# A change to a kernel

A Trainium2 kernel in raw Bass. Each change is traced through the code before it is run; then its result is given, and at the end why.

## The inputs

From the reference program:

~~~python
kernel_name = 'mk_flamingo_gated_d2_seqx_r4_0ba456'
~~~

The reference program's inputs, by name, type and shape:

~~~text
x: float32 [4, 512, 512]
ctx_512: float32 [4, 512, 128]
g_xattn: float32 [2]
g_ffn: float32 [2]
L0_xattn_Wq: float32 [128, 128]
L0_xattn_Wk: float32 [128, 128]
L0_xattn_gamma_raw: float32 []
L0_ffn_w_gate: float32 [2048, 512]
L0_ffn_w_up: float32 [2048, 512]
L0_ffn_w_down: float32 [512, 2048]
L1_xattn_Wc: float32 [512, 512]
L1_xattn_bc: float32 [512]
L1_ffn_gate_kernel: float32 [512, 8]
L1_ffn_w0_kernel: float32 [8, 512, 1024]
L1_ffn_w1_kernel: float32 [8, 512, 1024]
L1_ffn_wo_kernel: float32 [8, 1024, 512]
~~~

## The kernel

This version passes the check below. Parts that the changes do not touch are left out, as marked.

~~~python
from contextlib import ExitStack
import concourse.bass as bass
from concourse import mybir
P = 128
NB, S, D = 4, 512, 512
DC = 128
TPB = S // P
NT = NB * TPB
I = 2048
BLK = 32
# ... lines 11 to 17 stand in the diff
RING = 6
NCH = 12
CH = 1024
WSCALE = 64.0
EPS = 1e-5
DVE_TILES = 8
ACT_TILES = NT - DVE_TILES
QK_SCALE = float(HD) ** -0.5
SIM_SCALE = 1.0 / (float(DC // 4) ** 0.5 * 4)
# ... lines 27 to 31 left out
F32, BF16, F16 = mybir.dt.float32, mybir.dt.bfloat16, mybir.dt.float16
F8, I32, U32 = mybir.dt.float8e4, mybir.dt.int32, mybir.dt.uint32
AX = mybir.AxisListType.X
def beyond(step, n):
    return not isinstance(step, int) or step > n
def bass_flamingo(nc, x, ctx_512, g_xattn, g_ffn, Wq, Wk, gamma_raw, w_gate, w_up, w_down,
                  Wc, bc, gate_kernel, w0, w1, wo, out):
    with ExitStack() as stack:
        def sb(name, shape, dt):
            return stack.enter_context(nc.sbuf_tensor(name, shape, dt))
        def sem(name):
            return stack.enter_context(nc.semaphore(name))
        PS = stack.enter_context(nc.psum_tensor("PS", [P, 8 * 512], F32))
        bank = [PS[:, i * 512:(i + 1) * 512] for i in range(8)]
        X = sb("X", [P, NT * D], F32)
        C = sb("C", [P, NT * DC], F32)
        ident = sb("ident", [P, P], F32)
        ident_b = sb("ident_b", [P, P], BF16)
        ident_h = sb("ident_h", [P, P], F16)
# ... lines 51 to 53 left out
        stats = sb("stats", [P, NT * 6], F32)
# ... lines 55 to 57 left out
        rstd = sb("rstd", [P, NT], F32)
        nmr = sb("nmr", [P, NT], F32)
        R1 = sb("R1", [P, 16384], F32)
# ... lines 61 to 65 left out
        ln_stats = sem("ln_stats"); ln_pow = sem("ln_pow"); ln_ready = sem("ln_ready")
# ... lines 67 to 82 left out
        key, bit, cand, flip, cbits, keep, one = (ints(k) for k in range(7))
# ... lines 84 to 117 left out
        zt_sb = sem("zt_sb"); gu_ps = sem("gu_ps"); silu_sb = sem("silu_sb")
        inter_ready = sem("inter_ready")
        ib_ready = sem("ib_ready"); it_ps = sem("it_ps"); it_sb = sem("it_sb"); down_ps = sem("down_ps")
        down_half = sem("down_half")
        x2_done = sem("x2_done")
        WCT = R3[:, 0:2048]
        BC = R3[:, 2048:2560]
# ... lines 125 to 149 stand in the diff
        zeros = R2[:, 8192:8192 + D].bitcast(F16)
        upper = sb("upper", [P, P], F32)
        ones = sb("ones", [P, P], F32)
        ZHL = R1[:, 0:8192].bitcast(F16)
        GK = R2[:, 0:32]
        dz = [R2[:, 512 + 512 * n:1024 + 512 * n] for n in range(2)]
        dzt = [R2[:, 1536 + 512 * n:2048 + 512 * n] for n in range(2)]
# ... lines 157 to 162 left out
        WSL = [R2[:, 0:12288].bitcast(F16), R1[:, 0:12288].bitcast(F16)]
        ZT = [R1[:, 12288 + 1024 * n:13312 + 1024 * n].bitcast(F16) for n in range(2)]
        zin = [R1[:, 14336 + 1024 * n:15360 + 1024 * n].bitcast(F16) for n in range(2)]
        IH = R3[:, 0:1024].bitcast(F16)
        IL = R3[:, 1024:2048].bitcast(F16)
# ... lines 168 to 177 left out
        lg_ps = sem("lg_ps"); lg_sb = sem("lg_sb"); rstep = sem("rstep"); gap = sem("gap")
# ... lines 179 to 190 left out
        def count_from_one(engine, *sems):
            for s in sems:
                engine.sem_inc(s, 1)
        def sp_load(sp):
            sp.dma_start(C[:, :].rearrange("p (b t d) -> p b t d", b=NB, t=TPB),
# ... lines 196 to 204 left out
        def pool_consts(pool):
            nc.gpsimd.memset(ident[:], 0.0).then_inc(id0, 1)
# ... lines 207 to 211 left out
            nc.gpsimd.tensor_copy(ident_b[:], ident[:]).then_inc(id_ready, 1)
            nc.gpsimd.tensor_copy(ident_h[:], ident[:]).then_inc(id_ready, 1)
        def dve_moments(v, t):
            nc.vector.bn_stats(stats[:, bass.ds(t * 6, 6)], X[:, bass.ds(t * D, D)]).then_inc(ln_stats, 1)
        def ln_tiles(part):
            return slice(NT - 1, NT) if part else slice(0, NT - 1)
        def dve_ln_var(v, n, part):
            half, c, at = stats[:, :].rearrange("p (t k) -> p k t", k=6), ln_tiles(part), (2 * n + part) * 6
            v.wait_ge(ln_stats, n * NT + NT - 1 + part)
            nc.vector.tensor_tensor(lnt[:, 0, c], half[:, 1, c], half[:, 4, c], ALU.add).then_inc(ln_step, 1)
            nc.vector.tensor_tensor(lnt[:, 1, c], half[:, 1, c], half[:, 4, c], ALU.subtract).then_inc(ln_step, 1)
            nc.vector.tensor_tensor(lnt[:, 2, c], half[:, 2, c], half[:, 5, c], ALU.add).then_inc(ln_step, 1)
            v.wait_ge(ln_step, at + 3)
            nc.vector.tensor_tensor(lnt[:, 3, c], lnt[:, 1, c], lnt[:, 1, c], ALU.mult).then_inc(ln_step, 1)
            nc.vector.tensor_scalar(lnt[:, 4, c], lnt[:, 2, c], 1.0 / D, EPS, ALU.mult, ALU.add).then_inc(ln_step, 1)
            v.wait_ge(ln_step, at + 5)
            nc.vector.scalar_tensor_tensor(out=vare[:, c], in0=lnt[:, 3, c], scalar=0.25, in1=lnt[:, 4, c],
                                           op0=ALU.mult, op1=ALU.add).then_inc(ln_step, 1)
        def dve_ln_scale(v, n):
            dve_ln_var(v, n, 1)
            v.wait_ge(ln_pow, 2 * n + 2)
            nc.vector.scalar_tensor_tensor(out=nmr[:], in0=lnt[:, 0, :], scalar=-0.5, in1=rstd[:],
                                           op0=ALU.mult, op1=ALU.mult).then_inc(ln_ready, 1)
# ... lines 235 to 239 left out
        def pe_a(pe):
# ... lines 241 to 245 left out
            def turn(b):
                if b > 1:
                    pe.wait_ge(ht_sb, b - 1)
                for t in range(TPB):
                    mm = nc.tensor.transpose(bank[b % 2][:, t * P:(t + 1) * P],
                                             C[:, (b * TPB + t) * DC:(b * TPB + t + 1) * DC], ident[:])
                mm.then_inc(ht_ps, 1)
            def project(b):
                pe.wait_ge(ht_sb, b + 1)
                if b:
                    pe.wait_ge(qk_sb, b)
                nc.tensor.matmul(bank[2], WT[:, 0:128], HT[b % 2], start=True, stop=True)
                nc.tensor.matmul(bank[3], WT[:, 128:256], HT[b % 2], start=True, stop=True).then_inc(qk_ps, 1)
# ... lines 259 to 275 left out
            for b in range(NB):
                pe.wait_ge(a_ready, b * TPB + TPB)
                a = A[:, b * 2048:(b + 1) * 2048]
                for i in range(TPB):
                    to = bank[4 * (b % 2) + i]
# ... lines 281 to 287 left out
        def act_a(act):
# ... lines 289 to 303 left out
            def similarity(b):
                for tile in range(b * TPB, (b + 1) * TPB):
                    act.wait_ge(sim_ps, tile + 1)
                    nc.scalar.activation(SIM[:, tile * S:(tile + 1) * S], bank[4 + tile % TPB], ACT.Copy,
                                         scale=SIM_SCALE).then_inc(sim_sb, 1)
# ... lines 309 to 315 left out
        def act_search(act):
            act.wait_ge(sim_sb, NT)
            def search(n):
                act.wait_ge(cand_ready, n + 1)
                act.wait_ge(act_counts, n * ACT_TILES + 1)
                for t in range(DVE_TILES, NT):
                    nc.scalar.activation(junk[:, t * S:(t + 1) * S], SIM[:, t * S:(t + 1) * S], ACT.Sign,
                                         bias=cfloat[:, t:t + 1], scale=-1.0, accum_out=cnt[:, t:t + 1]).then_inc(act_counts, 1)
# ... lines 324 to 330 left out
        def dve_a(v):
# ... lines 332 to 349 left out
            def search(n, b):
# ... lines 351 to 360 left out
                for t in range(DVE_TILES):
                    nc.vector.tensor_scalar(junk[:, t * S:(t + 1) * S], SIM[:, t * S:(t + 1) * S],
                                            cfloat[:, t:t + 1], None, ALU.is_ge, ALU.add,
                                            accum_out=cnt[:, t:t + 1]).then_inc(dve_counts, 1)
# ... lines 365 to 384 left out
            for t in range(DVE_TILES, NT):
                nc.vector.tensor_scalar(junk[:, t * S:(t + 1) * S], SIM[:, t * S:(t + 1) * S],
                                        cfloat[:, t:t + 1], None, ALU.is_ge, ALU.add,
                                        accum_out=cnt[:, t:t + 1]).then_inc(dve_counts, 1)
# ... lines 389 to 405 left out
            for b in range(NB + 1):
# ... lines 407 to 411 left out
                for tile in range(b * TPB - TPB, b * TPB) if b else ():
                    if tile == NT - 1:
                        dve_ln_var(v, 1, 0)
                    xt = X[:, tile * D:(tile + 1) * D]
# ... lines 416 to 420 left out
        def pool_linear(pool):
            pool.wait_ge(coef_ready, 5)
            for t in range(NT):
                xt = X[:, t * D:(t + 1) * D]
# ... lines 425 to 427 left out
        def heads(ap):
            return ap.rearrange("p (h d) -> p h d", d=HD)
# ... lines 430 to 483 left out
        def dve_b_weights(v):
            n = UNIT // BLK
            def front(u, b, raw_u):
# ... lines 487 to 491 left out
                nc.vector.tensor_reduce(wam, blocks(raw_u), AX, ALU.max, apply_absolute_value=True).then_inc(wf_step, 1)
# ... lines 493 to 496 left out
                nc.vector.tensor_scalar(wsc[b], wpow, TINY, 0.25, ALU.max, ALU.mult).then_inc(wf_step, 1)
                w(3)
                nc.vector.reciprocal(wri[b], wsc[b]).then_inc(wri_ready, 1)
            def back(u, b):
# ... lines 501 to 507 left out
                nc.vector.tensor_scalar(wc, wc, 1.0, 1.5 * 2.0 ** 22, ALU.max, ALU.mult).then_inc(wq_step, 1)
                w(2)
                nc.vector.scalar_tensor_tensor(out=wy[b], in0=wy[b], scalar=6.0, in1=wc, op0=ALU.min,
                                               op1=ALU.add).then_inc(wq_step, 1)
                w(3)
                nc.vector.tensor_tensor(wy[b], wy[b], wc, ALU.subtract).then_inc(wq_step, 1)
# ... lines 514 to 516 left out
                nc.vector.scalar_tensor_tensor(out=blocks(wb), in0=blocks(wy[b]), scalar=-6.0, in1=spread(wsc[b], n),
                                               op0=ALU.max, op1=ALU.mult).then_inc(wb_ready, 1)
# ... lines 519 to 528 left out
            with v.Fori(2, 4) as m:
# ... lines 530 to 534 left out
            with v.Fori(4, 6) as m:
                front(2 * m, 0, R1[:, bass.ds((2 * m - 8) * UNIT, UNIT)])
                back(2 * m - 1, 1)
                front(2 * m + 1, 1, R1[:, bass.ds((2 * m - 7) * UNIT, UNIT)])
                back(2 * m, 0)
            back(11, 1)
        def pool_b_weights(pool):
            pool.wait_ge(c_in, 16)
            for u in range(12):
                if u > 8:
                    pool_keys(pool, u - 9)
                pool.wait_ge(wri_ready, u + 1)
                if u > 1:
                    pool.wait_ge(wb_ready, u - 1)
                raw_u = raw_unit(u) if u < 8 else R1[:, (u - 8) * UNIT:(u - 7) * UNIT]
# ... lines 550 to 555 stand in the diff
                for h in range(2):
                    pe.wait_ge(wtr_sb, 2 * u + 1)
                    for n in range(8):
                        mm = nc.tensor.transpose(bank[h].bitcast(BF16)[:, n * P:(n + 1) * P],
                                                 wb[:, cols(h, n):cols(h, n) + P], ident_b[:])
                    mm.then_inc(wtr_ps, 1)
            pe.wait_ge(id_ready, 2)
            with pe.Fori(0, 8) as u:
                turn(u, lambda h, n: (n % 4) * D + (2 * h + n // 4) * P)
            with pe.Fori(0, 4) as u:
                turn(u + 8, lambda h, n: (8 * h + n) * P)
                pe_keys(pe, u)
        def act_b_weights(act):
# ... lines 569 to 571 left out
            with act.Fori(0, 8) as u:
                for h in range(2):
                    act.wait_ge(wtr_ps, 2 * u + h + 1)
                    nc.scalar.copy(gu[:, 2 * h:2 * h + 2, bass.ds(u * 512, 512)],
                                   bank[h].bitcast(BF16).rearrange("p (k o) -> p k o", k=2)).then_inc(wtr_sb, 1)
            with act.Fori(0, 4) as u:
                act_key_parts(act, u)
                for h in range(2):
                    act.wait_ge(wtr_ps, 2 * u + h + 17)
                    nc.scalar.copy(dn[:, 8 * h:8 * h + 8, bass.ds(u * P, P)],
                                   bank[h].bitcast(BF16).rearrange("p (c o) -> p c o", c=8)).then_inc(wtr_sb, 1)
                act_keys(act, u)
        def quantize_act(v, src, n, dst, base, done):
            nb = n // BLK
            am, pw, sc, ri = bam[:, 0:nb], bpw[:, 0:nb], bsc[:, 0:nb], bri[:, 0:nb]
            nc.vector.tensor_reduce(am, blocks(src), AX, ALU.max, apply_absolute_value=True).then_inc(q_step, 1)
# ... lines 588 to 591 left out
            nc.vector.tensor_scalar(sc, pw, TINY, 16.0, ALU.max, ALU.mult).then_inc(q_step, 1)
            v.wait_ge(q_step, base + 3)
            nc.vector.reciprocal(ri, sc).then_inc(q_step, 1)
            v.drain()
            nc.vector.tensor_tensor(blocks(bf8[:, 0:n]), blocks(src), spread(ri, nb), ALU.mult,
# ... lines 597 to 600 left out
            nc.vector.tensor_tensor(blocks(dst), blocks(bq[:, 0:n]), spread(sc, nb), ALU.mult).then_inc(done, 1)
        def dve_b(v):
            def prep(i, base):
                v.wait_ge(z_ready, i + 1)
                if beyond(i, 0):
                    v.wait_ge(zt_ps, i)
                quantize_act(v, bz, D, bzb, base, zb_ready)
            def chain(i, half, base):
# ... lines 609 to 611 left out
                for n in range(2):
                    v.wait_ge(silu_sb, 2 * h + n + 1)
                    v.wait_ge(gu_ps, 4 * h + 2 * n + 2)
                    nc.vector.tensor_tensor(bin_[:, n * 512:(n + 1) * 512], bsg[:, n * 512:(n + 1) * 512],
                                            bank[2 + n], ALU.mult).then_inc(inter_ready, 1)
# ... lines 617 to 620 left out
            def finish(i):
                v.wait_ge(down_ps, i + 1)
                xt = X[:, bass.ds(i * D, D)]
                nc.vector.scalar_tensor_tensor(out=xt, in0=bank[5], scalar=tg[:, 2:3], in1=xt, op0=ALU.mult,
                                               op1=ALU.add).then_inc(x2_done, 1)
                v.wait_ge(x2_done, i + 1)
                nc.vector.bn_stats(stats[:, bass.ds(i * 6, 6)], xt).then_inc(ln_stats, 1)
            dve_ln_scale(v, 1)
            v.wait_ge(ln_ready, 2)
            def body(i, first=False, last=False):
                chain(i, 0, i * 18 + 12)
                v.wait_ge(ib_ready, i * 2 + 1)
                if not first:
                    finish(i - 1)
                chain(i, 1, i * 18 + 18)
                v.wait_ge(ib_ready, i * 2 + 2)
                if not last:
                    prep(i + 2, i * 18 + 24)
                    v.wait_ge(zb_ready, i + 3)
# ... lines 640 to 652 left out
        def pe_b(pe):
# ... lines 654 to 673 left out
            def turn(i, half):
                h = 2 * i + half
                pe.wait_ge(ib_ready, h + 1)
                if beyond(h, 0):
                    pe.wait_ge(it_sb, h)
                for c in range(8):
                    mm = nc.tensor.transpose(bank[4].bitcast(BF16)[:, c * P:(c + 1) * P],
                                             bib[:, c * P:(c + 1) * P], ident_b[:])
                mm.then_inc(it_ps, 1)
            def down(i, half):
# ... lines 684 to 690 left out
                mm.then_inc(down_ps if half else down_half, 1)
            def body(i, b, first=False):
                gate_up(i, b, 1, 0)
                if not first:
                    down(i - 1, 1)
                gate_up(i, b, 1, 1)
                turn(i, 0)
                zturn(i + 1)
                gate_up(i + 1, 1 - b, 0, 0)
                down(i, 0)
                gate_up(i + 1, 1 - b, 0, 1)
                turn(i, 1)
# ... lines 703 to 718 left out
        def act_b(act):
            def norm(i):
                if beyond(i, 0):
                    act.wait_ge(zb_ready, i)
                nc.scalar.activation(bz, X[:, bass.ds(i * D, D)], ACT.Identity, bias=nmr[:, bass.ds(i, 1)],
                                     scale=rstd[:, bass.ds(i, 1)]).then_inc(z_ready, 1)
            def zcopy(i, b):
# ... lines 726 to 728 left out
                nc.scalar.copy(bzt[b], bank[6].bitcast(BF16)[:, 0:512]).then_inc(zt_sb, 1)
            def silu(i, half):
                h = 2 * i + half
# ... lines 732 to 736 left out
            def icopy(i, half):
                h = 2 * i + half
                act.wait_ge(it_ps, h + 1)
                if half:
                    act.wait_ge(down_half, i + 1)
                elif beyond(i, 0):
                    act.wait_ge(down_ps, i)
                nc.scalar.copy(bit2, bank[4].bitcast(BF16)).then_inc(it_sb, 1)
            def body(i, b, last=False):
                if not last:
                    norm(i + 2)
                silu(i, 1)
                icopy(i, 0)
                zcopy(i + 1, 1 - b)
                silu(i + 1, 0)
                icopy(i, 1)
# ... lines 753 to 758 left out
            with act.Fori(0, NT // 2 - 2) as m:
# ... lines 760 to 762 left out
            body(NT - 2, 0, last=True)
            silu(NT - 1, 1)
            icopy(NT - 1, 0)
            act_projection(act)
            icopy(NT - 1, 1)
        def sp_c(sp):
# ... lines 769 to 847 stand in the diff
                act.wait_ge(cz_ready, i + 1)
# ... lines 849 to 950 stand in the diff
            def project(i):
                pe.wait_ge(ot_sb, i + 1)
                for k in range(4):
# ... lines 954 to 992 stand in the diff
            sp.wait_ge(zero_set, 1)
            sp.dma_start(XS[:, :].rearrange("(p r) n -> p r n", p=P),
                         zeros.unsqueeze(1).broadcast_to([P, NSLOT * SLOT // P, 2 * D])).then_inc(xs_zero, 16)
        def chunk_place(w, c):
            at = (c % 4) * 6 * CH + (c // 4) * 2 * CH
            return w[:, at:at + CH], w[:, at + CH:at + 2 * CH]
        def act_cut(act, s, n, c):
            act.wait_ge(wraw_in[c % RING], s * 32 + (c // RING) * 16 + 16)
            nc.scalar.activation(chunk_place(WSL[n], c)[0], raw[c % RING], ACT.Copy, scale=WSCALE).then_inc(cut_hi, 1)
        def dve_cut(v, s, n, c):
            hi, lo = chunk_place(WSL[n], c)
            v.wait_ge(cut_hi, s * NCH + c + 1)
            nc.vector.scalar_tensor_tensor(out=lo, in0=raw[c % RING], scalar=WSCALE, in1=hi, op0=ALU.mult,
                                           op1=ALU.subtract).then_inc(cut_lo, 1)
# ... lines 1007 to 1014 left out
        def pool_route_tables(pool):
            pool.wait_ge(dhi, NT)
            pool.wait_ge(lg_sb, 2)
# ... lines 1018 to 1026 left out
        def dve_route(v):
            dve_ln_scale(v, 3)
            v.wait_ge(ln_ready, 4)
            def prep(i, b):
                if beyond(i, 1):
                    v.wait_ge(dzt_ps, i - 1)
                    v.wait_ge(dlo, i - 1)
                    v.wait_ge(dhi, i - 1)
                nc.vector.tensor_scalar(dz[b], X[:, bass.ds(i * D, D)], rstd[:, bass.ds(i, 1)], nmr[:, bass.ds(i, 1)],
                                        ALU.mult, ALU.add).then_inc(dz_ready, 1)
            def low(i, b):
                v.wait_ge(dhi, i + 1)
                v.wait_ge(dz_ready, i + 1)
                nc.vector.tensor_tensor(ZHL[:, bass.ds(i * 1024 + 512, 512)], dz[b], ZHL[:, bass.ds(i * 1024, 512)],
                                        ALU.subtract).then_inc(dlo, 1)
            def logits(i, b):
                v.wait_ge(lg_ps, i + 2)
                nc.vector.tensor_copy(LG[:, bass.ds(i * NE, NE)], bank[2 + b][:, 0:NE]).then_inc(lg_sb, 1)
# ... lines 1045 to 1069 left out
            v.wait_ge(lg_sb, NT + 1)
# ... lines 1071 to 1120 left out
        def act_route(act):
# ... lines 1122 to 1124 left out
            def high(i, b):
                act.wait_ge(dz_ready, i + 1)
                nc.scalar.copy(ZHL[:, bass.ds(i * 1024, 512)], dz[b]).then_inc(dhi, 1)
# ... lines 1128 to 1142 left out
        def pe_route(pe):
            pe.wait_ge(gk_in, 16)
            def turn(i, b):
                pe.wait_ge(dz_ready, i + 1)
                if beyond(i, 1):
                    pe.wait_ge(dzt_sb, i - 1)
                for k in range(4):
                    mm = nc.tensor.transpose(bank[b][:, k * P:(k + 1) * P], dz[b][:, k * P:(k + 1) * P], ident[:])
                mm.then_inc(dzt_ps, 1)
# ... lines 1152 to 1179 left out
        def sp_slots(sp):
# ... lines 1181 to 1213 left out
            def turn(s, n):
                e = expert_of(s)
                for c in range(6):
                    load(e, s, c)
                store(s - 2, n)
                sp.wait_ge(slz_ps, s - 1)
                rows(s, n)
                for c in range(6, NCH):
                    load(e, s, c)
# ... lines 1223 to 1228 left out
        def pe_slots(pe):
            def zturn(s, n):
# ... lines 1231 to 1233 left out
                for hl in range(2):
                    for k in range(4):
                        for t in range(2):
                            at = t * 1024 + hl * 512 + k * P
# ... lines 1238 to 1240 left out
            def hidden(s, n, j):
# ... lines 1242 to 1248 left out
                for m in range(2):
                    c = 2 * j + m
                    for g in range(2):
                        for k in range(4):
                            for pw, pz in ((0, 0), (0, 1), (1, 0)):
                                at = k * 6 * CH + g * 2 * CH + pw * CH + c * P
# ... lines 1255 to 1259 left out
            def down(s, n, j):
# ... lines 1261 to 1266 left out
                for m in range(2):
                    c = 2 * j + m
                    for t in range(2):
                        for src, pw in ((IH, 0), (IL, 0), (IH, 1)):
                            at = (c // 2) * 6 * CH + 4 * CH + pw * CH + (c % 2) * D
# ... lines 1272 to 1275 left out
            def body(s, n, last):
                hidden(s, n, 1)
                down(s, n, 0)
                if not last:
                    zturn(s + 1, 1 - n)
                hidden(s, n, 2)
                down(s, n, 1)
                hidden(s, n, 3)
                down(s, n, 2)
                if not last:
                    hidden(s + 1, 1 - n, 0)
                down(s, n, 3)
# ... lines 1288 to 1298 left out
        def act_slots(act):
# ... lines 1300 to 1307 left out
            def pair(s, j, cut=None):
# ... lines 1309 to 1312 left out
                nc.scalar.activation(two(SL[b]), two(PS[:, 1024 * b:1024 * b + 1024])[:, :, 0:SLOT], ACT.Silu,
                                     scale=1.0 / WSCALE).then_inc(sl_sb, 1)
# ... lines 1315 to 1326 left out
            def body(s, n, left):
                for j in range(1, 4):
                    pair(s, j, (s + 1, 1 - n) if left else None)
                    if left and j == 2:
                        zcopy(s + 1, 1 - n)
                out_copy(s, n)
                if left:
                    pair(s + 1, 0, (s + 2, n) if left > 1 else None)
# ... lines 1335 to 1345 left out
        def dve_slots(v):
# ... lines 1347 to 1351 left out
            def pair(s, j, cut=None):
# ... lines 1353 to 1365 left out
                nc.vector.tensor_tensor(IL[:, 512 * j:512 * j + 512], IT[b], IH[:, 512 * j:512 * j + 512],
                                        ALU.subtract).then_inc(il_sb, 1)
# ... lines 1368 to 1375 left out
            def body(s, n, left):
                for j in range(1, 4):
                    pair(s, j, (s + 1, 1 - n) if left else None)
                    if left and j == 2:
                        zcopy(s + 1, 1 - n)
                out_copy(s, n)
                if left:
                    pair(s + 1, 0, (s + 2, n) if left > 1 else None)
# ... lines 1384 to 1395 left out
        def pool_gather(pool):
            pool.wait_ge(y_out[0], (NSLOT + 1) // 2 * 16)
            pool.wait_ge(y_out[1], NSLOT // 2 * 16)
            for t in range(NT):
                for k in range(2):
                    nc.gpsimd.indirect_dma_start(
                        out=R1[:, (2 * t + k) * D:(2 * t + k + 1) * D], out_offset=None, in_=YS[:, :],
                        in_offset=bass.IndirectOffsetOnAxis(ap=posi[:, k * NT + t:k * NT + t + 1], axis=0)
                    ).then_inc(gathered[t], 16)
        def dve_combine(v):
            for t in range(NT):
                xt = X[:, t * D:(t + 1) * D]
                v.wait_ge(gathered[t], 32)
                nc.vector.scalar_tensor_tensor(out=xt, in0=R1[:, 2 * t * D:(2 * t + 1) * D], scalar=wts[:, 0, t:t + 1],
                                               in1=xt, op0=ALU.mult, op1=ALU.add).then_inc(half_added, 1)
                v.wait_ge(half_added, t + 1)
                nc.vector.scalar_tensor_tensor(out=xt, in0=R1[:, (2 * t + 1) * D:(2 * t + 2) * D],
                                               scalar=wts[:, 1, t:t + 1], in1=xt, op0=ALU.mult,
                                               op1=ALU.add).then_inc(x4_done, 1)
        @block.sync
        def _(sp):
# ... lines 1417 to 1422 left out
            for b in range(NB):
                sp.wait_ge(x4_done, (b + 1) * TPB)
                sp.dma_start(out[b].rearrange("(t p) d -> p t d", p=P),
                             X[:, b * TPB * D:(b + 1) * TPB * D].rearrange("p (t d) -> p t d", t=TPB)).then_inc(stored, 16)
# ... lines 1427 to 1441 left out
        def _(act):
            count_from_one(act, act_counts, kt_sb, wtr_sb)
            act_a(act)
            act_search(act)
            act_b_weights(act)
            act_b(act)
            act_c(act)
            act_route(act)
# ... lines 1450 to 1456 stand in the diff
            pe_c(pe)
            pe_route(pe)
# ... lines 1459 to 1465 stand in the diff
            dve_c(v)
            dve_route(v)
            dve_slots(v)
            dve_combine(v)
_INS = ['x', 'ctx_512', 'g_xattn', 'g_ffn', 'L0_xattn_Wq', 'L0_xattn_Wk', 'L0_xattn_gamma_raw', 'L0_ffn_w_gate',
        'L0_ffn_w_up', 'L0_ffn_w_down', 'L1_xattn_Wc', 'L1_xattn_bc', 'L1_ffn_gate_kernel', 'L1_ffn_w0_kernel',
        'L1_ffn_w1_kernel', 'L1_ffn_wo_kernel']
def kernel(**inputs):
# ... lines 1474 to 1485 left out
    out = nc.dram_tensor("out_0_dram", (NB, S, D), F32, kind="ExternalOutput").ap()
# ... lines 1487 to 1489 left out
~~~

## The check

Each version is built for the chip and then run in the instruction-level simulator with its race detector on. The run must end, and the outputs must be finite and agree with the reference within bounds. A version can fail by a data race, a semaphore race, a deadlock, NaN or inf, wrong values, a read of memory that it has not written, or a refusal by the build. The simulator fills memory that was never written with NaN and refuses most reads of bytes that still belong to an earlier tile.

## Change 1, to the kernel above

~~~diff
--- before.py
+++ after.py
@@ -11,7 +11,6 @@
 TOPK = int(S * 0.3)
 NH, HD = 16, 32
 NG = 4
-NP = NH // 2
 NE, MLP = 8, 1024
 SLOT = 256
 NSLOT = (2 * NT * P - NE) // SLOT + NE
@@ -125,25 +124,32 @@
         WCR = R3[:, 2560:4608]
         KTA = wring[:, :].bitcast(F16)
         cks = R1[:, 8192:9216].bitcast(F16)
-        qs = R1[:, 1024:2048].bitcast(F16)
-        QTH = R1[:, 2048:3072].bitcast(F16)
-        cz = R1[:, 3072:3584]
-        prob = [R1[:, 3584 + 1024 * n:4608 + 1024 * n] for n in range(2)]
-        probT = [R1[:, 5632 + 1024 * n:6656 + 1024 * n] for n in range(2)]
-        osb = R1[:, 7680:8192]
-        cot = R1[:, 8192:8704]
-        cu = R1[:, 8704:9216]
-        cmx = R1[:, 9216:9220]
-        cnm = R1[:, 9220:9224]
-        csum = R1[:, 9224:9228]
-        crs = R1[:, 9232:9248]
+        VO = R1[:, 0:4096].rearrange("p (c g n) -> p c g n", c=NT, g=NG)
+        qs = R1[:, 4096:5120].bitcast(F16)
+        QTH = [R1[:, 5120 + 1024 * n:6144 + 1024 * n].bitcast(F16) for n in range(3)]
+        PT = [R1[:, 8192 + 512 * n:8704 + 512 * n] for n in range(8)]
+        OT = [R1[:, 12288 + 512 * n:12800 + 512 * n] for n in range(2)]
+        sel = R1[:, 13440:13696].bitcast(BF16)
+        mp = R1[:, 13696:13760].bitcast(BF16)
+        mask = R1[:, 13760:13764]
+        RM = [R1[:, 13824 + 256 * n:14080 + 256 * n].bitcast(BF16) for n in range(2)]
+        cot = R1[:, 14336:14848]
+        cu = R1[:, 14848:15360]
+        osb = R1[:, 15360:15872]
+        cmx = R1[:, 15872:15888]
+        cnr = R1[:, 15888:15904]
+        crs = R1[:, 15904:15920]
+        cz = WCR[:, 0:512]
         wc_in = sem("wc_in"); wct_ps = sem("wct_ps"); wct_sb = sem("wct_sb")
         khi = sem("khi"); klo = sem("klo"); kt_ps = sem("kt_ps"); kt_sb = sem("kt_sb")
+        vo_step = sem("vo_step"); mask_set = sem("mask_set")
         cz_ready = sem("cz_ready"); qhi = sem("qhi"); qlo = sem("qlo"); qt_ps = sem("qt_ps")
         qt_sb = sem("qt_sb")
-        s_ps = sem("s_ps"); max_done = sem("max_done"); nmax = sem("nmax"); exp_done = sem("exp_done")
-        t_ps = sem("t_ps"); pt_dve = sem("pt_dve"); pt_act = sem("pt_act"); pv_ps = sem("pv_ps")
-        rs_done = sem("rs_done"); onorm = sem("onorm"); ot_ps = sem("ot_ps"); ot_sb = sem("ot_sb")
+        s_ps = sem("s_ps"); max_done = sem("max_done"); mp_step = sem("mp_step"); mt_ps = sem("mt_ps")
+        rm_done = sem("rm_done")
+        st_ps = sem("st_ps"); exp_done = sem("exp_done"); pv_ps = sem("pv_ps"); oc_sb = sem("oc_sb")
+        ont_ps = sem("ont_ps"); rs_done = sem("rs_done"); onorm = sem("onorm")
+        ot_ps = sem("ot_ps"); ot_sb = sem("ot_sb")
         wc_ps = sem("wc_ps"); wc_used = sem("wc_used"); x3_done = sem("x3_done")
         XS = nc.dram_tensor("slot_rows", [NSLOT * SLOT, 2 * D], F16)
         YS = nc.dram_tensor("slot_out", [NSLOT * SLOT, D], F32)
@@ -550,6 +556,17 @@
                 nc.gpsimd.tensor_tensor(blocks(wy[u % 2]), blocks(raw_u), spread(wri[u % 2], UNIT // BLK),
                                         ALU.mult).then_inc(wy_ready, 1)
             pool_keys(pool, 3)
+            pool_values(pool)
+        def pool_values(pool):
+            nc.gpsimd.memset(VO, 1.0).then_inc(vo_step, 1)
+            nc.gpsimd.memset(sel, 0.0).then_inc(vo_step, 1)
+            nc.gpsimd.memset(mp, 0.0).then_inc(vo_step, 1)
+            pool.wait_ge(vo_step, 3)
+            for g in range(NG):
+                nc.gpsimd.memset(sel[32 * g:32 * g + 32, g * P:(g + 1) * P], 1.0).then_inc(vo_step, 1)
+            pool.wait_ge(vo_step, 3 + NG)
+            nc.gpsimd.tensor_copy(VO[:, :, :, 0:HD],
+                                  C[:, :].rearrange("p (c g n) -> p c g n", c=NT, g=NG)).then_inc(vo_step, 1)
         def pe_b_weights(pe):
             def turn(u, cols):
                 pe.wait_ge(wb_ready, u + 1)
@@ -769,79 +786,109 @@
             sp.wait_ge(wtr_ps, 24)
             sp.dma_start(WCR.rearrange("p (t i) -> p t i", t=4), Wc.rearrange("(t p) i -> p t i", p=P)).then_inc(wc_in, 16)
             sp.dma_start(BC, bc.partition_broadcast(P)).then_inc(wc_in, 16)
+        LEAD, LAG = 24, 4
+        STEPS = NT * NH
+        def eight(ap, w):
+            return ap.rearrange("p (h d) -> p h d", d=w)
         def dve_c(v):
             dve_ln_scale(v, 2)
+            nc.vector.tensor_reduce(mask, ident[:, :].rearrange("p (q j) -> p j q", j=4), AX, ALU.add).then_inc(mask_set, 1)
             v.wait_ge(ln_ready, 3)
             def prep(i):
                 v.wait_ge(qhi, i * 2)
                 v.wait_ge(qlo, i * 2)
-                nc.vector.tensor_scalar(cz, X[:, bass.ds(i * D, D)], rstd[:, bass.ds(i, 1)], nmr[:, bass.ds(i, 1)],
+                nc.vector.tensor_scalar(cz, X[:, i * D:(i + 1) * D], rstd[:, i:i + 1], nmr[:, i:i + 1],
                                         ALU.mult, ALU.add).then_inc(cz_ready, 1)
             def low(i):
                 v.wait_ge(qhi, i * 2 + 2)
                 nc.vector.tensor_tensor(parts(qs, 2), heads(cz), parts(qs, 0), ALU.subtract).then_inc(qlo, 1)
                 v.wait_ge(qlo, i * 2 + 1)
                 nc.vector.tensor_copy(parts(qs, 3), parts(qs, 2)).then_inc(qlo, 1)
-            def peak(i, p, early=False):
-                q, n = i * NP + p, p % 2
-                v.wait_ge(s_ps, q + 1)
-                if not early:
-                    v.wait_ge(exp_done, q - 1)
-                nc.vector.tensor_reduce(cmx[:, 2 * n:2 * n + 2],
-                                        PS[:, 1024 * n:1024 * n + 1024].rearrange("p (h t) -> p h t", h=2),
-                                        AX, ALU.max).then_inc(max_done, 1)
-                v.wait_ge(max_done, q + 1)
-                nc.vector.tensor_scalar(cnm[:, 2 * n:2 * n + 2], cmx[:, 2 * n:2 * n + 2], -QK_SCALE, None,
-                                        ALU.mult).then_inc(nmax, 1)
-            def body(i, first, last):
-                for p in range(NP):
-                    q, n = i * NP + p, p % 2
-                    v.wait_ge(t_ps, q + 1)
-                    if not (first and p < 2):
-                        v.wait_ge(pv_ps, q - 1)
-                    nc.vector.tensor_copy(probT[n][:, 0:512], bank[4]).then_inc(pt_dve, 1)
-                    if p < NP - 2:
-                        peak(i, p + 2)
-                    elif not last:
-                        peak(i + 1, p + 2 - NP)
-                    if p == 0 and not first:
-                        normalise(i - 1)
-                    nc.vector.reciprocal(crs[:, 2 * p:2 * p + 2], csum[:, 2 * n:2 * n + 2]).then_inc(rs_done, 1)
-                    if p == 0 and not last:
-                        prep(i + 1)
-                    if p == 1 and not last:
-                        v.wait_ge(qt_ps, i * 2 + 2)
-                        low(i + 1)
-                    if p == 2 and not first:
-                        residual(i - 1)
-            def normalise(i):
-                v.wait_ge(pv_ps, i * NP + NP)
-                v.wait_ge(rs_done, i * NP + NP)
-                v.wait_ge(ot_ps, i + 1)
-                nc.vector.tensor_tensor(heads(osb), heads(bank[6]), crs.unsqueeze(2).broadcast_to([P, NH, HD]),
-                                        ALU.mult).then_inc(onorm, 1)
-                v.wait_ge(onorm, i + 1)
+            def peak(n):
+                v.wait_ge(s_ps, n + 1)
+                if n % NH == 0 and n:
+                    v.wait_ge(mp_step, n // NH * 4)
+                nc.vector.tensor_reduce(cmx[:, n % NH:n % NH + 1], bank[n % 3], AX, ALU.max).then_inc(max_done, 1)
+            def split(i):
+                m = cmx.rearrange("p (g j) -> p g j", j=4)
+                r = cnr.rearrange("p (g j) -> p g j", j=4)
+                part = lambda n: mp.rearrange("p (g r) -> p g r", r=32)[:, :, 4 * n:4 * n + 4]
+                v.wait_ge(max_done, (i + 1) * NH)
+                v.wait_ge(mt_ps, i)
+                nc.vector.tensor_scalar(part(0), m, -1.0, None, ALU.mult).then_inc(mp_step, 1)
+                v.wait_ge(mp_step, i * 4 + 1)
+                nc.vector.scalar_tensor_tensor(out=r, in0=m, scalar=-1.0, in1=part(0), op0=ALU.mult,
+                                               op1=ALU.subtract).then_inc(mp_step, 1)
+                v.wait_ge(mp_step, i * 4 + 2)
+                nc.vector.tensor_copy(part(1), r).then_inc(mp_step, 1)
+                v.wait_ge(mp_step, i * 4 + 3)
+                nc.vector.tensor_tensor(part(2), r, part(1), ALU.subtract).then_inc(mp_step, 1)
+            def spread_max(i):
+                v.wait_ge(mt_ps, i + 1)
+                if i > 1:
+                    v.wait_ge(st_ps, (i - 1) * NH)
+                nc.vector.tensor_tensor(RM[i % 2].rearrange("p (j s) -> p j s", j=4),
+                                        bank[7].bitcast(BF16)[:, 0:P].unsqueeze(1).broadcast_to([P, 4, P]),
+                                        mask.unsqueeze(2).broadcast_to([P, 4, P]), ALU.mult).then_inc(rm_done, 1)
+            def normalise(i, half):
+                v.wait_ge(ont_ps, 2 * i + half + 1)
+                if half == 0:
+                    v.wait_ge(ot_ps, i)
+                o = eight(bank[7], 64)
+                c = crs[:, 8 * half:8 * half + 8]
+                nc.vector.reciprocal(c, o[:, :, HD]).then_inc(rs_done, 1)
+                v.wait_ge(rs_done, 2 * i + half + 1)
+                nc.vector.tensor_tensor(eight(osb[:, 256 * half:256 * half + 256], HD), o[:, :, 0:HD],
+                                        c.unsqueeze(2).broadcast_to([P, 8, HD]), ALU.mult).then_inc(onorm, 1)
             def residual(i):
-                v.wait_ge(wc_ps, i + 2)
-                v.wait_ge(x3_done, i + 1)
+                v.wait_ge(wc_ps, i + 1)
+                v.wait_ge(x3_done, i)
                 nc.vector.tensor_tensor(cu, bank[7], BC, ALU.add).then_inc(wc_used, 1)
                 v.wait_ge(wc_used, i + 1)
-                xt = X[:, bass.ds(i * D, D)]
+                xt = X[:, i * D:(i + 1) * D]
                 nc.vector.scalar_tensor_tensor(out=xt, in0=cu, scalar=tg[:, 1:2], in1=xt, op0=ALU.mult,
                                                op1=ALU.add).then_inc(x3_done, 1)
-                v.wait_ge(x3_done, i + 2)
-                nc.vector.bn_stats(stats[:, bass.ds(i * 6, 6)], xt).then_inc(ln_stats, 1)
+                v.wait_ge(x3_done, i + 1)
+                nc.vector.bn_stats(stats[:, i * 6:(i + 1) * 6], xt).then_inc(ln_stats, 1)
             v.wait_ge(wc_in, 32)
+            v.wait_ge(wct_ps, 4)
+            v.wait_ge(mask_set, 1)
+            v.wait_ge(vo_step, 8)
             prep(0)
             low(0)
-            peak(0, 0, True)
-            peak(0, 1, True)
-            body(0, True, False)
-            with v.Fori(1, NT - 1) as i:
-                body(i, False, False)
-            body(NT - 1, False, True)
+            prep(1)
+            for n in range(8):
+                peak(n)
+            low(1)
+            for n in range(8, NH):
+                peak(n)
+            split(0)
+            spread_max(0)
+            prep(2)
+            for n in range(NH, LEAD):
+                peak(n)
+            low(2)
+            for i in range(NT):
+                for s in range(NH):
+                    n = i * NH + s + LEAD
+                    if n < STEPS:
+                        peak(n)
+                    if s == 4 and i + 3 < NT:
+                        prep(i + 3)
+                    if s == 5 and i:
+                        normalise(i - 1, 1)
+                    if s == 7 and i + 1 < NT:
+                        split(i + 1)
+                    if s == 8 and i + 3 < NT:
+                        low(i + 3)
+                    if s == 9 and i:
+                        residual(i - 1)
+                    if s == 11 and i + 1 < NT:
+                        spread_max(i + 1)
+                    if s == 14:
+                        normalise(i, 0)
             dve_ln_var(v, 3, 0)
-            normalise(NT - 1)
+            normalise(NT - 1, 1)
             residual(NT - 1)
         def act_c(act):
             def high(i):
@@ -849,102 +896,94 @@
                 act.wait_ge(qt_ps, i * 2)
                 for n in (0, 1):
                     nc.scalar.copy(parts(qs, n), heads(cz)).then_inc(qhi, 1)
-            def qcopy(i, half, first=False):
+            def qcopy(i, half):
                 act.wait_ge(qt_ps, i * 2 + half + 1)
-                if not first:
-                    act.wait_ge(s_ps, (i - 1) * NP + 4 + 4 * half)
-                nc.scalar.copy(QTH[:, 1024 * half:1024 * half + 1024], bank[7].bitcast(F16)).then_inc(qt_sb, 1)
-            def exps(i, p, early=False):
-                q, n = i * NP + p, p % 2
-                act.wait_ge(nmax, q + 1)
-                if not early:
-                    act.wait_ge(t_ps, q - 1)
-                    act.wait_ge(rs_done, q - 1)
-                for j in range(2):
-                    mm = nc.scalar.activation(prob[n][:, j * 512:(j + 1) * 512], bank[2 * n + j], ACT.Exp,
-                                              bias=cnm[:, 2 * n + j:2 * n + j + 1], scale=QK_SCALE,
-                                              accum_out=csum[:, 2 * n + j:2 * n + j + 1])
-                mm.then_inc(exp_done, 1)
-            def body(i, first, last):
-                for p in range(NP):
-                    q, n = i * NP + p, p % 2
-                    if p < NP - 1:
-                        exps(i, p + 1, first and p == 0)
-                    elif not last:
-                        exps(i + 1, 0)
-                    act.wait_ge(t_ps, q + 1)
-                    if not (first and p < 2):
-                        act.wait_ge(pv_ps, q - 1)
-                    nc.scalar.copy(probT[n][:, 512:1024], bank[5]).then_inc(pt_act, 1)
-                    if p == 0 and not last:
-                        high(i + 1)
-                    if p == 1 and not first:
-                        ocopy(i - 1)
-                    if p == 3 and not last:
-                        qcopy(i + 1, 0)
-                    if p == 5 and not last:
-                        qcopy(i + 1, 1)
+                if i > 2:
+                    act.wait_ge(st_ps, (i - 2) * NH)
+                nc.scalar.copy(QTH[i % 3][:, 1024 * half:1024 * half + 1024], bank[7].bitcast(F16)).then_inc(qt_sb, 1)
+            def exps(k):
+                act.wait_ge(st_ps, k + 1)
+                if k > 7:
+                    act.wait_ge(pv_ps, k - 7)
+                nc.scalar.activation(PT[k % 8], bank[3 + k % 2], ACT.Exp, scale=QK_SCALE).then_inc(exp_done, 1)
+            def unload(i, half):
+                act.wait_ge(pv_ps, i * NH + 8 * half + 8)
+                if i:
+                    act.wait_ge(ont_ps, 2 * i + half - 1)
+                nc.scalar.copy(OT[half], bank[5 + half]).then_inc(oc_sb, 1)
             def ocopy(i):
-                act.wait_ge(ot_ps, i + 2)
-                act.wait_ge(wc_ps, i + 1)
+                act.wait_ge(ot_ps, i + 1)
+                act.wait_ge(wc_ps, i)
                 nc.scalar.copy(cot, bank[7]).then_inc(ot_sb, 1)
             high(0)
-            qcopy(0, 0, True)
-            qcopy(0, 1, True)
-            exps(0, 0, True)
-            body(0, True, False)
-            with act.Fori(1, NT - 1) as i:
-                body(i, False, False)
-            body(NT - 1, False, True)
+            qcopy(0, 0)
+            qcopy(0, 1)
+            high(1)
+            qcopy(1, 0)
+            qcopy(1, 1)
+            high(2)
+            for i in range(NT):
+                for s in range(NH):
+                    exps(i * NH + s)
+                    if s == 0 and i + 2 < NT:
+                        qcopy(i + 2, 0)
+                    if s == 2 and i + 2 < NT:
+                        qcopy(i + 2, 1)
+                    if s == 3 and i:
+                        unload(i - 1, 1)
+                    if s == 5 and i + 3 < NT:
+                        high(i + 3)
+                    if s == 7 and i:
+                        ocopy(i - 1)
+                    if s == 12:
+                        unload(i, 0)
+            unload(NT - 1, 1)
             ocopy(NT - 1)
         def pe_c(pe):
             def queries(i, half):
                 pe.wait_ge(qlo, i * 2 + 2)
-                if half:
-                    pe.wait_ge(qt_sb, i * 2 + 1)
                 for h in range(8):
                     mm = nc.tensor.transpose(bank[7].bitcast(F16)[:, h * P:(h + 1) * P],
                                              qs[:, (half * 8 + h) * P:(half * 8 + h + 1) * P], ident_h[:])
                 mm.then_inc(qt_ps, 1)
-            def scores(i, p, early=False):
-                q, n = i * NP + p, p % 2
-                pe.wait_ge(qt_sb, i * 2 + p // 4 + 1)
-                if not early:
-                    pe.wait_ge(exp_done, q - 1)
-                b = i // TPB
+            def scores(n):
+                i, h = n // NH, n % NH
+                pe.wait_ge(qt_sb, i * 2 + h // 8 + 1)
+                if n > 2:
+                    pe.wait_ge(max_done, n - 2)
+                at = i // TPB * 2048 + h // 4 * 512
+                nc.tensor.matmul(bank[n % 3], QTH[i % 3][:, h * P:(h + 1) * P], KTA[:, at:at + 512], start=True,
+                                 stop=True).then_inc(s_ps, 1)
+            def mturn(i):
+                pe.wait_ge(mp_step, i * 4 + 4)
+                nc.tensor.transpose(bank[7].bitcast(BF16)[:, 0:P], mp, ident_b[:]).then_inc(mt_ps, 1)
+            def scores_t(k):
+                i, g, c = k // NH, k % NH // 4, k % 4
+                pe.wait_ge(rm_done, i + 1)
+                if k > 1:
+                    pe.wait_ge(exp_done, k - 1)
+                to = bank[3 + k % 2]
+                at = i // TPB * 2048 + g * 512 + c * P
+                nc.tensor.matmul(to, sel[:, g * P:(g + 1) * P], RM[i % 2], start=True, stop=False)
+                nc.tensor.matmul(to, KTA[:, at:at + P], QTH[i % 3][:, g * 512:(g + 1) * 512], start=False,
+                                 stop=True).then_inc(st_ps, 1)
+            def values(k):
+                i, g, c = k // NH, k % NH // 4, k % 4
+                pe.wait_ge(exp_done, k + 1)
+                if k % 8 == 0 and i:
+                    pe.wait_ge(oc_sb, 2 * (i - 1) + g // 2 + 1)
+                p = PT[k % 8].rearrange("p (h j s) -> p h j s", j=2, s=P)
                 for j in range(2):
-                    h = 2 * p + j
-                    mm = nc.tensor.matmul(bank[2 * n + j], QTH[:, h * P:(h + 1) * P],
-                                          KTA[:, bass.ds(b * 2048 + (h // 4) * 512, 512)], start=True, stop=True)
-                mm.then_inc(s_ps, 1)
-            def turn(i, p, early=False):
-                q, n = i * NP + p, p % 2
-                pe.wait_ge(exp_done, q + 1)
-                if not early:
-                    pe.wait_ge(pt_dve, q)
-                    pe.wait_ge(pt_act, q)
-                for j in range(2):
-                    for t in range(TPB):
-                        mm = nc.tensor.transpose(bank[4 + j][:, t * P:(t + 1) * P],
-                                                 prob[n][:, j * 512 + t * P:j * 512 + (t + 1) * P], ident[:])
-                mm.then_inc(t_ps, 1)
-            def values(i, p):
-                q, n = i * NP + p, p % 2
-                pe.wait_ge(pt_dve, q + 1)
-                pe.wait_ge(pt_act, q + 1)
-                if p == 0:
-                    pe.wait_ge(onorm, i)
-                b = i // TPB
-                for j in range(2):
-                    h = 2 * p + j
-                    for t in range(TPB):
-                        mm = nc.tensor.matmul(bank[6][:, h * HD:(h + 1) * HD],
-                                              probT[n][:, j * 512 + t * P:j * 512 + (t + 1) * P],
-                                              C[:, bass.ds((b * TPB + t) * DC + (h // 4) * HD, HD)],
-                                              start=(t == 0), stop=(t == TPB - 1))
+                    mm = nc.tensor.matmul(bank[5 + g // 2][64 * j:64 * j + 64, g % 2 * 256:g % 2 * 256 + 256],
+                                          VO[:, i // TPB * TPB + c, g, :], p[:, :, j, :], start=(c == 0), stop=(c == 3))
                 mm.then_inc(pv_ps, 1)
+            def vturn(i, half):
+                pe.wait_ge(oc_sb, 2 * i + half + 1)
+                for q in range(4):
+                    mm = nc.tensor.transpose(bank[7][:, q * P:(q + 1) * P], OT[half][:, q * P:(q + 1) * P], ident[:])
+                mm.then_inc(ont_ps, 1)
             def oturn(i):
-                pe.wait_ge(onorm, i + 1)
+                pe.wait_ge(onorm, 2 * i + 2)
                 for k in range(4):
                     mm = nc.tensor.transpose(bank[7][:, k * P:(k + 1) * P], osb[:, k * P:(k + 1) * P], ident[:])
                 mm.then_inc(ot_ps, 1)
@@ -954,39 +993,62 @@
                     mm = nc.tensor.matmul(bank[7], cot[:, k * P:(k + 1) * P], WCT[:, k * D:(k + 1) * D],
                                           start=(k == 0), stop=(k == 3))
                 mm.then_inc(wc_ps, 1)
-            def body(i, first, last):
-                for p in range(NP):
-                    turn(i, p, first and p == 0)
-                    if p < NP - 2:
-                        scores(i, p + 2)
-                    elif not last:
-                        scores(i + 1, p + 2 - NP)
-                    if p:
-                        values(i, p - 1)
-                    elif not first:
-                        values(i - 1, NP - 1)
-                    if p == 1 and not first:
-                        pe.wait_ge(qt_sb, i * 2 + 2)
-                        oturn(i - 1)
-                    if p == 2 and not first:
-                        project(i - 1)
-                    if p == 3 and not last:
-                        if not first:
-                            pe.wait_ge(wc_used, i)
-                        queries(i + 1, 0)
-                    if p == 5 and not last:
-                        queries(i + 1, 1)
             queries(0, 0)
+            pe.wait_ge(qt_sb, 1)
             queries(0, 1)
             pe.wait_ge(kt_sb, 2 * NB + 1)
             pe.wait_ge(wct_sb, 1)
-            scores(0, 0, True)
-            scores(0, 1, True)
-            body(0, True, False)
-            with pe.Fori(1, NT - 1) as i:
-                body(i, False, False)
-            body(NT - 1, False, True)
-            values(NT - 1, NP - 1)
+            for n in range(NH):
+                scores(n)
+            pe.wait_ge(qt_sb, 2)
+            queries(1, 0)
+            pe.wait_ge(qt_sb, 3)
+            queries(1, 1)
+            pe.wait_ge(qt_sb, 4)
+            mturn(0)
+            for n in range(NH, LEAD):
+                scores(n)
+            for i in range(NT):
+                for s in range(NH):
+                    k = i * NH + s
+                    scores_t(k)
+                    if k + LEAD < STEPS:
+                        scores(k + LEAD)
+                    if k % 2 and k > LAG:
+                        values(k - 1 - LAG)
+                        values(k - LAG)
+                    if s == 0 and i + 2 < NT:
+                        pe.wait_ge(rm_done, 1)
+                        if i:
+                            pe.wait_ge(onorm, 2 * i - 1)
+                        queries(i + 2, 0)
+                    if s == 2 and i + 2 < NT:
+                        pe.wait_ge(qt_sb, 2 * i + 5)
+                        queries(i + 2, 1)
+                    if s == 5 and i:
+                        if i + 2 < NT:
+                            pe.wait_ge(qt_sb, 2 * i + 6)
+                        pe.wait_ge(onorm, 2 * i - 1)
+                        vturn(i - 1, 1)
+                    if s == 7 and i:
+                        oturn(i - 1)
+                    if s == 8 and i:
+                        project(i - 1)
+                    if s == 10 and i + 1 < NT:
+                        if i:
+                            pe.wait_ge(wc_used, i)
+                        pe.wait_ge(qt_sb, 2 * min(i + 3, NT))
+                        mturn(i + 1)
+                    if s == 13:
+                        if i + 1 < NT:
+                            pe.wait_ge(rm_done, i + 2)
+                        if i:
+                            pe.wait_ge(wc_used, i)
+                        vturn(i, 0)
+            for k in range(STEPS - LAG, STEPS):
+                values(k)
+            pe.wait_ge(onorm, 2 * NT - 1)
+            vturn(NT - 1, 1)
             oturn(NT - 1)
             project(NT - 1)
         def sp_zero(sp):
@@ -1450,7 +1512,7 @@
             act_slots(act)
         @block.tensor
         def _(pe):
-            count_from_one(pe, kt_ps, lg_ps, ot_ps, wc_ps)
+            count_from_one(pe, kt_ps, lg_ps)
             pe_a(pe)
             pe_b_weights(pe)
             pe_b(pe)
@@ -1459,7 +1521,7 @@
             pe_slots(pe)
         @block.vector
         def _(v):
-            count_from_one(v, lg_sb, x3_done)
+            count_from_one(v, lg_sb)
             dve_a(v)
             dve_b_weights(v)
             dve_b(v)
~~~

### Trace

1. Hunks in order.
   - Constants: `NP` goes.
   - Buffers: phase-c views of `R1` are redrawn. New are `VO` 0:4096, `qs` 4096:5120, three `QTH` 5120:8192, eight `PT` 8192:12288, two `OT` 12288:13312, `sel`, `mp`, `mask`, two `RM`, then `cot`, `cu`, `osb`, `cmx`, `cnr`, `crs` up to 15920. `cz` moves into `WCR`. New semaphores include `vo_step`, `mp_step`, `mt_ps`, `rm_done`, `st_ps`, `oc_sb`, `ont_ps`.
   - Pool: `pool_values` fills `VO`, `sel`, `mp`.
   - `dve_c`: peaks on banks 0-2, max split, `spread_max`, `normalise`, `residual`.
   - `act_c`: exps from banks 3-4 into `PT`, unload of banks 5-6.
   - `pe_c`: scores, transposed scores, values; bank 7 shared by six uses.
   - Counts: `ot_ps`, `wc_ps`, `x3_done` no longer start from one.

2. Layout of the new views. 5120+3·1024 = 8192, 8192+8·512 = 12288, 12288+2·512 = 13312. `sel` is 256 fp32 = 512 bf16 = `NG*P`; `mp` is 64 fp32 = 128 bf16; `RM` ends at 14336, where `cot` starts. No two new views overlap, and 15920 is below 16384.

3. Does `pool_values` overwrite raw weights still in use? Raw units 8 and 9 lie in `R1` 0:4096 if `UNIT` is 2048. Pool reads them itself, DVE's reduce precedes `wri_ready`, and at u=11 pool has waited `wb_ready` 10, so DVE has finished back(9). Those reads are closed. Where the other weight scratch and the phase-b buffers lie is left out, so `sel` and `mp` beside back(11), and `VO` across phase b, cannot be checked.

4. `vo_step`: three memsets, wait 3, four memsets of `sel`, wait 7, copy makes 8. DVE waits 8 before `prep(0)` and before writing `mp`. PE reaches `sel` only after `rm_done` and `VO` only after `exp_done`, both behind DVE's wait. Each memset of `sel` starts at partition 0, 32, 64 or 96. Every first read has a writer.

5. Is the max subtraction right? `mask[p,j]` sums `ident[p,4q+j]`, so it is 1 where p%4 = j. `mp` column 32g+4n+j holds part n of minus the max of head 4g+j; unused columns stay 0. After `mturn`, `RM[p,j,s]` keeps row p only for its j. `sel` for g sums rows 32g to 32g+31, so each (j,s) column gets the three parts, that is, -max to about fp32. The second matmul adds keys times queries with `start=False`. Exp then has the softmax argument. Three bf16 parts suffice.

6. Values layout. Row 64j+n, column (g%2, hh, s) holds head 4g+2hh+j. `vturn` block q = 2(g%2)+hh gives columns 128q+64j+n, so index 2q+j of `eight(bank[7], 64)` is head 8·half+2q+j. Column `HD` is the sum from the ones. Could `start=True` for g=1 clear g=0 in bank 5? The Trainium skill's PSUM page says a first matmul clears bits, not data, over the bank and the quadrants written. Group g=0 has run c=0..3 before g=1 starts, and j=0 and j=1 occupy different quadrants. No open group is cleared. K=128, M=64, N=256 fits one bank, and the output starts at partition 0 or 64.

7. Banks 0-2. `scores(n)` waits `max_done` n-2, so peak n-3 on the same bank is done. Peak 16(i+1)+15 runs at s=7, just before `split(i+1)` waits `max_done` 16(i+2). The next peak, n=16(i+2), waits `mp_step` 4(i+2), which that split provides. At i=14, s=7 gives n=255 and `split(15)`; closed.

8. Banks 3-4 and `PT`. `scores_t(k)` waits exp k-2; `exps(k)` waits `pv_ps` k-7, so values k-8 has left `PT[k%8]`. At odd k from 5, PE issues values k-5 and k-4; at 255 that is 250 and 251, then 252 to 255 follow the loop. No exp waits on a later PE position: values(k-8) is issued by loop k-3 at the latest.

9. Banks 5-6. `values(16i)` waits `oc_sb` 2i-1 and `values(16i+8)` waits 2i, matching `unload(i-1,0)` and `unload(i-1,1)`. `unload(i-1,1)` needs `pv_ps` 16i, issued by PE at s=3 of tile i; ACT reaches it after exp 16i+3, whose `st_ps` is given before. `OT` reuse waits `ont_ps` 2i+half-1. Closed.

10. Bank 7, prologue: queries(0,0), `qt_sb` 1, queries(0,1), `qt_sb` 2, queries(1,0), 3, queries(1,1), 4, `mturn(0)`. queries(2,0) then waits `rm_done` 1. Each overwrite follows its reader.

11. Bank 7, middle tile i=5. s=0 waits `onorm` 9 (normalise(4,0)). s=2 waits `qt_sb` 15. s=5 waits `qt_sb` 16, then vturn(4,1). s=7 `oturn(4)` waits `onorm` 10. s=8 `project(4)` waits `ot_sb` 5. s=10 waits `wc_used` 5 and `qt_sb` 16, then mturn(6). s=13 waits `rm_done` 7. Every reader is covered. At i=14 the queries vanish: `onorm` 27 guards s=5 and min(17,16) gives `qt_sb` 32. At i=15 s=13 waits `wc_used` 15; the tail waits `onorm` 31.

12. Can these waits close a cycle? PE s=10 needs DVE's residual at s=9, behind peak 16i+33, whose scores PE issued at s=9. DVE s=11 needs mturn(i+1) from s=10 and scores(16i+35) from s=11; that scores call needs peak 16i+32. PE s=13 needs ACT's unload after exp 16i+12 and values 16i+7, issued at s=11. PE s=0 needs DVE s=14 of the tile before, behind peak 16i+22, issued by then. Startup: DVE's `low(1)` needs high(1), which needs prep(1) and `qt_ps` 2; high(2) needs prep(2), after `spread_max(0)`, which needs only ACT's qcopy(1,1). No cycle.

13. Query buffers. `high(i+3)` waits `qt_ps` 2i+6, so `qs` is free; `prep` waits `qhi` and `qlo` for `cz`. `qcopy(i)` waits `st_ps` 16(i-2), so tile i-3 has left `QTH[i%3]`; its plain scores were issued earlier on PE, whose matmuls complete in program order by the Trainium skill's TensorE page. `spread_max(i)` waits `st_ps` 16(i-1) for `RM`.

14. Moved counts. `residual(i)` waits `wc_ps` i+1 and `x3_done` i; `ocopy` waits `ot_ps` i+1, `wc_ps` i; all start at zero now. `osb` half 0 waits `ot_ps` i. `v.wait_ge(wct_ps, 4)` protects `WCR` under `cz`; the increments of `wct_ps` are left out, as are any waits of SP before refilling `wring` under `KTA`.

15. Phase boundaries. `ZHL` overwrites `VO` only after `dz_ready`, which follows the last residual and so `wc_ps` 16, behind all values. `dve_ln_var(v, 3, 0)` needs 15 stats of the pass; residual(14) gives the last. All preps are past by then.

16. No printed line gives a fault. The riskiest access is the shared bank 7, closed by the `onorm`, `qt_sb`, `ot_sb`, `rm_done` and `wc_used` waits in step 11. The doubt left lies in unseen placement of phase-b scratch and the count of `wct_ps`. The forecast is that it passes.

Verdict before the run: it passes the check (chance of passing: 76 in 100).

### Result

The version passed the check. It also gave the right result on a Trainium2 chip.

## Why change 1 passed

A near version failed with a data race:

~~~text
RaceCondition: Serialization hazard (Pool instruction with Q7 core 0 writing SBUF partitions 32-47 then Pool instruction with Q7 core 2 writing SBUF partitions 32-47): the earlier instruction is Pool instruction #58 and engine Pool is only synchronized with Pool instructions through #56 when the current instruction issues; two Q7 cores both reading, or both writing, the same 16 SBUF partitions at the same time can corrupt data and hang the Pool engine (seen on trn2 hardware). Make the Pool engine wait for the earlier instruction's completion before it issues the current one.
Earlier instruction:
[cut]
~~~

From that version to this one:

~~~diff
--- before.py
+++ after.py
@@ -565,4 +565,5 @@
             for g in range(NG):
                 nc.gpsimd.memset(sel[32 * g:32 * g + 32, g * P:(g + 1) * P], 1.0).then_inc(vo_step, 1)
+            pool.wait_ge(vo_step, 3 + NG)
             nc.gpsimd.tensor_copy(VO[:, :, :, 0:HD],
                                   C[:, :].rearrange("p (c g n) -> p c g n", c=NT, g=NG)).then_inc(vo_step, 1)
~~~

The place where this could most easily have broken is on Pool, in `pool_values`. The loop `nc.gpsimd.memset(sel[32 * g:32 * g + 32, g * P:(g + 1) * P], 1.0)` starts at partitions 0, 32, 64 and 96. The cores are counted from the operand's start, so for g=1 core 0 writes partitions 32-47. The following `nc.gpsimd.tensor_copy(VO[:, :, :, 0:HD], ...)` starts at 0, so there core 2 writes 32-47.

The two write different bytes (`sel` and `VO`), so no data order demands a wait between them. The rule comes from the message: two Q7 cores both writing the same 16 partitions at once can corrupt data and hang Pool. The GPSIMD page adds that consecutive Pool instructions are no barrier between cores.

`pool.wait_ge(vo_step, 3 + NG)` keeps it right: it waits for all three full memsets and all four `sel` memsets. The near version lacks only that line. Its message names #58, with Pool synchronized through #56. Likely #56 is the `mp` memset covered by `pool.wait_ge(vo_step, 3)`, #58 the g=1 memset, and the later one the copy. That earlier wait likewise separates the full memsets from the `sel` ones, whose four blocks share no partitions.

The trace in hindsight. Step 4 decided it without seeing why: it counted "wait 7, copy makes 8" and listed the start partitions, but closed on "Every first read has a writer". It never tested which core writes which partitions, so the need for the second wait went unexplained, and step 16 ranked bank 7 as riskiest.

Step 12 is false in `spread_max(0)` "needs only ACT's qcopy(1,1)": `mturn(0)` also waits `mp_step` 4 from `split(0)`, which follows 16 peaks. The order still holds. Step 1 also miscounts: it gives bank 7 six uses, but five functions of `pe_c` write it (`queries`, `mturn`, `vturn`, `oturn` and `project`).

Steps 3 and 14 rested on left-out lines (phase-b scratch, `wct_ps`, the `wring` refill). The simulator pass found no fault there in the run.

To carry over. When Pool instructions with different start partitions follow each other, check which Q7 core serves each 16-partition block, and look for a completion wait between them even if their bytes do not overlap.
